# A change to a kernel

A Trainium2 kernel in Tile for eight cores. Each change is traced through the code before it is run; then its result is given, and at the end why.

## The inputs

From the reference program:

~~~python
kernel_name = 'mk_decoder_postln_d1_seqx_r2_06634d'
~~~

The reference program's inputs, by name, type and shape, before any split over the cores:

~~~text
x: bfloat16 [8, 512, 512]
ctx_2048: bfloat16 [8, 512, 1024]
mask_BxS2_fk1: bfloat16 [8, 512]
L0_attn_pos: bfloat16 [1023, 1, 512]
L0_attn_in_proj_weight: bfloat16 [1536, 512]
L0_attn_in_proj_bias: bfloat16 [1536]
L0_attn_pos_proj_weight: bfloat16 [512, 512]
L0_attn_pos_proj_bias: bfloat16 [512]
L0_attn_out_proj_weight: bfloat16 [512, 512]
L0_attn_out_proj_bias: bfloat16 [512]
L0_attn_r_w_bias: bfloat16 [16, 32]
L0_attn_r_r_bias: bfloat16 [16, 32]
L0_xattn_W_src: bfloat16 [1024, 1024]
L0_xattn_b_src: bfloat16 [1024]
L0_xattn_W_tgt: bfloat16 [512, 512]
L0_xattn_b_tgt: bfloat16 [512]
L0_xattn_W_out: bfloat16 [512, 1024]
L0_xattn_b_out: bfloat16 [512]
L0_ffn_w1: bfloat16 [2048, 512]
L0_ffn_b1: bfloat16 [2048]
L0_ffn_w2: bfloat16 [512, 2048]
L0_ffn_b2: bfloat16 [512]
~~~

## The kernel

This version passes the check below.

~~~python
import numpy as np
import ml_dtypes
import concourse.bass as bass
from concourse import mybir
from concourse.kernels.custom_comms.operand import get_peer_info
from concourse.libnrt import ArmIdentity
F32 = mybir.dt.float32
BF = mybir.dt.bfloat16
F16 = mybir.dt.float16
ALU = mybir.AluOpType
ACT = mybir.ActivationFunctionType
AX = mybir.AxisListType
ALL8 = ("core_a", "core_b", "hbm")
GROUPS = [list(range(8))]
def input_shard_spec():
    return {
        "x": (None, ALL8, None),
        "ctx_2048": (ALL8, None, None),
        "mask_BxS2_fk1": (ALL8, None),
        "L0_attn_pos_proj_bias": (ALL8,),
        "L0_attn_pos_proj_weight": (ALL8, None),
        "L0_attn_out_proj_weight": (ALL8, None),
        "L0_xattn_W_src": (ALL8, None),
        "L0_xattn_W_tgt": (ALL8, None),
        "L0_xattn_W_out": (ALL8, None),
        "L0_ffn_w1": (ALL8, None),
        "L0_ffn_w2": (None, ALL8),
    }
def _consts():
    bf = ml_dtypes.bfloat16
    ident = np.eye(128, dtype=np.float32).astype(bf)
    rel = np.zeros((128, 4, 4, 4, 8), np.float32)
    for hg in range(4):
        for h4 in range(4):
            for j in range(8):
                rel[hg * 32 + h4 * 8 + j, h4, hg, :, j] = 1.0
    ind = np.zeros((128, 128), np.float32)
    for q in range(128):
        ind[(q % 32) // 8, q] = 1.0
    neg = np.zeros((128, 16, 4, 8), np.float32)
    for p in range(4):
        neg[p] = -1e30
        neg[p, :, p, :] = 0.0
    bm = np.zeros((128, 32), np.float32)
    for h4 in range(4):
        bm[32 * h4 : 32 * h4 + 32, 8 * h4 : 8 * h4 + 8] = 1.0
    bo = np.zeros((128, 4, 8), np.float32)
    for m in range(4):
        bo[0:64, m, 2 * m] = 1.0
        bo[64:128, m, 2 * m + 1] = 1.0
    rest = np.concatenate([ind, bm, rel.reshape(128, 512), neg.reshape(128, 512), bo.reshape(128, 32)], axis=1)
    return ident, rest.astype(bf)
def kernel(tc, ins, outs):
    nc = tc.nc
    out = outs[0]
    c_ident, c_rest = _consts()
    d_ident = nc.inline_tensor(c_ident, name="c_ident")
    d_rest = nc.inline_tensor(c_rest, name="c_rest")
    from contextlib import ExitStack
    with ExitStack() as es:
        P = es.enter_context(tc.sbuf_pool(name="persist", bufs=1))
        W2 = es.enter_context(tc.sbuf_pool(name="work2", bufs=2))
        W4 = es.enter_context(tc.sbuf_pool(name="work4", bufs=4))
        PS = es.enter_context(tc.psum_pool(name="ps", bufs=3))
        PB = es.enter_context(tc.psum_pool(name="pb", bufs=2))
        PT = es.enter_context(tc.psum_pool(name="pt", bufs=1))
        def psb(name="ps"):
            return PS.tile([128, 512], F32, name=name, tag="ps")
        def psc(name="st", dt=F32):
            return PB.tile([128, 2, 512], dt, name=name, tag="st")
        wz = W2.tile([128, 512], BF, name="wz", tag="ex")
        nc.vector.memset(wz[:], 0.0)
        sel = P.tile([128, 3, 128], BF, name="sel")
        nc.vector.memset(sel[:], 0.0)
        for k in range(3):
            nc.vector.memset(sel[32 * k : 32 * k + 1, k, :], 1.0)
        rows = P.tile([128, 512], BF, name="rows")
        nc.vector.memset(rows[:], 0.0)
        b1n = P.tile([128, 128], BF, name="b1n")
        nc.vector.memset(b1n[:], 0.0)
        ones = P.tile([128, 1], BF, name="ones")
        nc.vector.memset(ones[:], 1.0)
        eps = P.tile([128, 1], F32, name="eps")
        nc.vector.memset(eps[:], 1e-5)
        warm = P.tile([1, 1], F32, name="warm")
        nc.scalar.preload_act_table_set("natural_log_exp_and_others")
        nc.scalar.activation(warm[:], eps[0:1, :], ACT.Exp)
        ident = P.tile([128, 128], BF, name="ident")
        nc.sync.dma_start(out=ident[:], in_=d_ident[:, :])
        xn = P.tile([128, 4, 512], BF, name="xn", tag="t5")
        natI = P.tile([128, 12, 512], BF, name="natI", tag="gA")
        wi = ins["L0_attn_in_proj_weight"]
        def load_i(c):
            for m in (4 * c, 4 * c + 2):
                nc.sync.dma_start(
                    out=natI[:, m : m + 2, :],
                    in_=wi[128 * m : 128 * m + 256, :].rearrange("(m p) e -> p m e", p=128),
                )
        for i in range(4):
            (nc.sync, nc.scalar)[i % 2].dma_start(
                out=xn[:, i, :],
                in_=ins["x"][:, 16 * i : 16 * i + 16, :].rearrange("t s e -> s t e"),
            )
        brow = P.tile([64, 128], BF, name="brow")
        def bload(r0, n, src, eng=None):
            (eng or nc.sync).dma_start(out=brow[r0 : r0 + n, :], in_=src.rearrange("(c p) -> c p", p=128))
        bload(0, 8, ins["L0_attn_in_proj_bias"][0:1024], nc.gpsimd)
        bload(8, 4, ins["L0_attn_r_w_bias"][:, :].rearrange("h d -> (h d)"), nc.gpsimd)
        bload(12, 4, ins["L0_attn_r_r_bias"][:, :].rearrange("h d -> (h d)"), nc.gpsimd)
        for k in range(2):
            nc.gpsimd.dma_start(
                out=brow[16:17, 64 * k : 64 * k + 64],
                in_=ins["L0_attn_pos_proj_bias"][:].rearrange("(o p) -> o p", o=1),
            )
        natP = P.tile([64, 512], BF, name="natP", tag="np")
        nc.scalar.dma_start(out=natP[:], in_=ins["L0_attn_pos_proj_weight"][:, :])
        posn = P.tile([16, 512], BF, name="posn")
        nc.scalar.dma_start(out=posn[0:15, :], in_=ins["L0_attn_pos"][0:15, :, :].rearrange("r o e -> r (o e)"))
        load_i(0)
        load_i(1)
        def row(k):
            return rows[32 * k : 32 * k + 1, :]
        def bias_mm(ps, k, **kw):
            nc.tensor.matmul(ps, sel[:, k, :], rows[:], start=True, stop=False, **kw)
        def rload(k, src, eng):
            eng.dma_start(out=row(k), in_=src.rearrange("(o p) -> o p", o=1))
        rload(0, ins["L0_attn_in_proj_bias"][1024:1536], nc.sync)
        natS = P.tile([128, 1024], BF, name="natS", tag="u4")
        nc.sync.dma_start(out=natS[:], in_=ins["L0_xattn_W_src"][:, :])
        load_i(2)
        crest = P.tile([128, 1216], BF, name="crest")
        nc.sync.dma_start(out=crest[:], in_=d_rest[:, :])
        cind = crest[:, 0:128]
        cbm = crest[:, 128:160]
        crel = crest[:, 160:672].rearrange("p (r c) -> p r c", r=4)
        cneg = crest[:, 672:1184]
        cbo = crest[:, 1184:1216].rearrange("p (m h) -> p m h", m=4)
        brow2 = P.tile([64, 128], BF, name="brow2")
        def bload2(r0, n, src):
            nc.sync.dma_start(out=brow2[r0 : r0 + n, :], in_=src.rearrange("(c p) -> c p", p=128))
        bload2(28, 4, ins["mask_BxS2_fk1"][0, :])
        bload2(0, 8, ins["L0_xattn_b_src"][:])
        bload2(8, 4, ins["L0_xattn_b_tgt"][:])
        bload2(12, 16, ins["L0_ffn_b1"][:])
        natW = P.tile([128, 3072], BF, name="natW", tag="t6")
        natC = natW[:, 0:512]
        nc.sync.dma_start(out=natC[0:64, :], in_=ins["L0_attn_out_proj_weight"][:, :])
        nc.sync.dma_start(out=natC[64:128, :], in_=ins["L0_xattn_W_tgt"][:, :])
        ctxn = P.tile([128, 4, 1024], BF, name="ctxn", tag="gC")
        nc.sync.dma_start(out=ctxn[:], in_=ins["ctx_2048"][0, :, :].rearrange("(i p) f -> p i f", p=128))
        natD = natW[:, 512:1024]
        nc.sync.dma_start(out=natD[0:64, :], in_=ins["L0_xattn_W_out"][:, 0:512])
        nc.sync.dma_start(out=natD[64:128, :], in_=ins["L0_xattn_W_out"][:, 512:1024])
        nat1 = natW[:, 1024:2048].rearrange("p (a e) -> p a e", a=2)
        nc.sync.dma_start(out=nat1, in_=ins["L0_ffn_w1"][:, :].rearrange("(a p) e -> p a e", p=128))
        nat2 = natW[:, 2048:3072].rearrange("p (d h) -> p d h", d=4)
        nc.sync.dma_start(out=nat2, in_=ins["L0_ffn_w2"][:, :].rearrange("(d p) h -> p d h", p=128))
        rload(1, ins["L0_attn_out_proj_bias"][:], nc.sync)
        rload(2, ins["L0_xattn_b_out"][:], nc.sync)
        nc.sync.dma_start(out=b1n[0:16, :], in_=ins["L0_ffn_b1"][:].rearrange("(c p) -> c p", p=128))
        b2n = P.tile([128, 512], BF, name="b2n")
        nc.sync.dma_start(out=b2n[:], in_=ins["L0_ffn_b2"][:].partition_broadcast(128))
        maskb = P.tile([128, 512], BF, name="maskb")
        nc.sync.dma_start(out=maskb[:], in_=ins["mask_BxS2_fk1"][0, :].partition_broadcast(128))
        flip = [0]
        def evac(dst, src):
            flip[0] ^= 1
            if flip[0]:
                nc.vector.tensor_copy(dst, src)
            else:
                nc.scalar.copy(dst, src)
        def tp(blocks, kind="tp"):
            pool = {"tp": PT, "st": PB, "ps": PS}[kind]
            t = pool.tile([128, len(blocks), 128], BF, name="t_" + kind, tag=kind)
            for k, b in enumerate(blocks):
                n = b.shape[0]
                nc.tensor.transpose(t[0 : b.shape[1], k, 0:n], b, ident[0:n, 0:n])
            return t
        wI = P.tile([128, 4, 1536], BF, name="wI", tag="gB")
        xT = P.tile([128, 4, 512], BF, name="xT")
        def in_t(m, kind):
            t = tp([natI[:, m, 128 * e : 128 * e + 128] for e in range(4)], kind)
            (evac if m < 8 else nc.scalar.copy)(wI[:, :, 128 * m : 128 * m + 128], t[:])
        wm = PT.tile([128, 512], F32, name="wm", tag="tp")
        for _ in range(7):
            nc.tensor.matmul(wm[:], wz[:, 0:128], wz[:], start=True, stop=True)
        for i in range(4):
            t = tp([xn[:, i, 128 * e : 128 * e + 128] for e in range(4)], ("ps", "st")[i % 2])
            evac(xT[:, :, 128 * i : 128 * i + 128], t[:])
        bt_ps = PT.tile([128, 17], BF, name="bt_ps", tag="tp")
        nc.tensor.transpose(bt_ps[:, 0:17], brow[0:17, :], ident[0:17, 0:17])
        bT = P.tile([128, 17], F32, name="bT")
        nc.vector.tensor_copy(bT[:], bt_ps[:])
        bqw = P.tile([128, 4], F32, name="bqw")
        nc.vector.tensor_tensor(bqw[:], bT[:, 0:4], bT[:, 8:12], ALU.add)
        bqr = P.tile([128, 4], F32, name="bqr")
        nc.vector.tensor_tensor(bqr[:], bT[:, 0:4], bT[:, 12:16], ALU.add)
        in_t(0, "ps")
        in_t(1, "st")
        posT = P.tile([128, 4, 16], BF, name="posT")
        t = tp([posn[0:15, 128 * e : 128 * e + 128] for e in range(4)])
        nc.vector.tensor_copy(posT[:, :, 0:15], t[:, :, 0:15])
        sP = P.tile([128, 4, 2, 64], BF, name="sP")
        t = tp([natP[:, 128 * e : 128 * e + 128] for e in range(4)])
        nc.vector.tensor_copy(sP[:, :, 0, :], t[:, :, 0:64])
        nc.scalar.copy(sP[:, :, 1, :], t[:, :, 0:64])
        pps = PS.tile([128, 16], F32, name="pps", tag="ps")
        for e in range(4):
            nc.tensor.matmul(pps[:, 0:15], sP[:, e, :, :].rearrange("p a f -> p (a f)"), posT[:, e, 0:15], start=(e == 0), stop=(e == 3))
        pmine = P.tile([128, 16], BF, name="pmine")
        nc.vector.memset(pmine[:], 0.0)
        nc.vector.tensor_scalar(pmine[:, 0:15], pps[:, 0:15], bT[:, 16:17], None, ALU.add)
        pall = P.tile([128, 8, 16], BF, name="pall")
        sSrc = P.tile([128, 8, 128], BF, name="sSrc", tag="u0")
        wSrc = P.tile([128, 8, 8, 128], BF, name="wSrc", tag="gW")
        t = tp([natS[:, 128 * f : 128 * f + 128] for f in range(8)], "st")
        nc.vector.tensor_copy(sSrc[:, 0:4, :], t[:, 0:4, :])
        nc.scalar.copy(sSrc[:, 4:8, :], t[:, 4:8, :])
        with tc.collective(replica_groups=GROUPS, shared_outs=[pall[:], wSrc[:]], sems=2) as cc:
            inc = cc.remote_dma_broadcast_einops(pall[:], pmine[:], remote_sem=cc.sems[0], repeat="R p f -> S p R f")
            inc2 = cc.remote_dma_broadcast_einops(wSrc[:], sSrc[:], remote_sem=cc.sems[1], repeat="R p e f -> S p R e f")
            cc.wait_inc(cc.sems[0], inc, acquire=[pall[:]])
            cc.wait_inc(cc.sems[1], inc2, acquire=[wSrc[:]])
        qq = P.tile([128, 2, 4, 512], BF, name="qq", tag="qq")
        qT = qq[:, 0, :, :]
        qrT = qq[:, 1, :, :]
        kT = P.tile([128, 4, 512], BF, name="kT", tag="t1")
        vS = P.tile([128, 4, 512], BF, name="vS", tag="t2")
        for m in range(4):
            if m < 2:
                in_t(m + 2, "st")
            ps = psb()
            for e in range(4):
                nc.tensor.matmul(ps[:], wI[:, e, 128 * m : 128 * m + 128], xT[:, e, :], start=(e == 0), stop=(e == 3))
            nc.scalar.activation(qT[:, m, :], ps[:], ACT.Identity, bias=bqw[:, m : m + 1])
            nc.vector.tensor_scalar(qrT[:, m, :], ps[:], bqr[:, m : m + 1], None, ALU.add)
        sO = P.tile([128, 4, 64], BF, name="sO")
        sT = P.tile([128, 4, 64], BF, name="sT")
        sD = P.tile([128, 4, 128], BF, name="sD", tag="u3")
        s1 = P.tile([128, 4, 256], BF, name="s1", tag="u1")
        s2 = P.tile([128, 2, 512], F16, name="s2", tag="u2")
        wO = P.tile([128, 8, 4, 64], BF, name="wO")
        wT = P.tile([128, 4, 8, 64], BF, name="wT")
        wD = P.tile([128, 8, 4, 128], BF, name="wD")
        w1 = P.tile([128, 8, 4, 256], BF, name="w1")
        w2 = P.tile([128, 8, 2, 512], F16, name="w2")
        for m in range(4, 8):
            in_t(m, ("ps", "st")[m % 2])
        for m in range(4):
            ps = psb()
            for e in range(4):
                nc.tensor.matmul(ps[:], wI[:, e, 512 + 128 * m : 512 + 128 * m + 128], xT[:, e, :], start=(e == 0), stop=(e == 3))
            nc.scalar.activation(kT[:, m, :], ps[:], ACT.Identity, bias=bT[:, 4 + m : 5 + m])
        bt2 = PT.tile([128, 32], BF, name="bt2", tag="tp")
        nc.tensor.transpose(bt2[:], brow2[0:32, :], ident[0:32, 0:32])
        bU = P.tile([128, 32], F32, name="bU")
        nc.vector.tensor_copy(bU[:], bt2[:])
        maskp = bU[:, 28:32]
        mdiag = P.tile([128, 4, 128], BF, name="mdiag")
        for i in range(4):
            nc.vector.tensor_scalar(mdiag[:, i, :], ident[:], maskp[:, i : i + 1], None, ALU.mult)
        cT = P.tile([128, 8, 512], BF, name="cT", tag="gD")
        V = P.tile([128, 4, 8, 65], BF, name="V")
        nc.vector.tensor_scalar(
            V[:, :, :, 64], maskp.unsqueeze(2).to_broadcast([128, 4, 8]), 0.0, None, ALU.not_equal
        )
        KT = P.tile([128, 4, 512], BF, name="KT", tag="KT")
        ctxT = P.tile([128, 4, 512], BF, name="ctxT", tag="t3")
        scale1 = float(1.0 / np.sqrt(32.0))
        pT = P.tile([128, 4, 512], BF, name="pT", tag="t4")
        sA = P.tile([128, 8, 4, 64], BF, name="sA", tag="t5")
        xA = P.tile([128, 4, 8, 64], BF, name="xA", tag="xA")
        def k_mms(m):
            ps = psb()
            mms = []
            for f in range(8):
                mms.append(lambda f=f: nc.tensor.matmul(
                    ps[:], wSrc[:, m, f, :], cT[:, f, :], start=(f == 0), stop=(f == 7), skip_group_check=True
                ))
            return ps, mms
        def k_out(m, ps):
            nc.scalar.activation(KT[:, m, :], ps[:], ACT.Identity, bias=bU[:, m : m + 1])
        def run(mms, n=99):
            for _ in range(min(n, len(mms))):
                mms.pop(0)()
        def v_proj(i):
            ps = psb()
            for f in range(8):
                nc.tensor.matmul(ps[:], cT[:, f, 128 * i : 128 * i + 128], wSrc[:, 4:8, f, :], start=(f == 0), stop=(f == 7))
            nc.scalar.copy(V[:, i, :, 0:64], ps[:].rearrange("p (h d) -> p h d", h=8))
        def vs_mms(i):
            ps = psb()
            mms = [lambda: bias_mm(ps[:], 0, skip_group_check=True)]
            for e in range(4):
                mms.append(lambda e=e: nc.tensor.matmul(
                    ps[:], xT[:, e, 128 * i : 128 * i + 128], wI[:, e, 1024:1536], start=False, stop=(e == 3), skip_group_check=True
                ))
            return ps, mms
        sps = {}
        dd, rcp, pns = {}, {}, {}
        def s_head(r):
            if r == 0:
                sps[r] = psb("sps")[:]
            elif r == 3:
                sps[r] = PT.tile([128, 512], F32, name="sps", tag="tp")[:]
            else:
                sps[r] = psc("sps")[:, 0, :]
            sp = sps[r]
            nc.tensor.matmul(sp, cind, cneg, start=True, stop=False, skip_group_check=True)
            for i in range(4):
                nc.tensor.matmul(
                    sp[:, 128 * i : 128 * i + 128], hsb[:, 128 * i : 128 * i + 128], crel[:, r, :],
                    start=False, stop=False, skip_group_check=True,
                )
        def s_tiny(r, i):
            sp = sps[r]
            for hg in range(4):
                for j in range(4):
                    tok = slice(128 * i + 32 * j, 128 * i + 32 * j + 32)
                    co = 128 * i + 32 * hg
                    nc.tensor.matmul(
                        sp[32 * j : 32 * j + 32, co : co + 32],
                        qT[32 * r : 32 * r + 32, hg, tok], kT[32 * r : 32 * r + 32, hg, tok],
                        start=False, stop=True, skip_group_check=True,
                        tile_position=(32 * r, 32 * j),
                    )
        def s_max(r):
            s3 = sps[r].rearrange("p (g k) -> p g k", k=32)
            mx = W2.tile([128, 16], F32, name="mx")
            nc.vector.tensor_reduce(mx[:], s3, AX.X, ALU.max)
            dd[r] = W4.tile([128, 16, 32], F32, name="dsub", tag="f0")
            nc.vector.tensor_tensor(dd[r][:], s3, mx[:].unsqueeze(2).to_broadcast([128, 16, 32]), ALU.subtract)
            nc.scalar.activation(dd[r][:], dd[r][:], ACT.Exp, scale=scale1)
        def s_sum(r):
            sm = W2.tile([128, 16], F32, name="sm")
            nc.vector.tensor_reduce(sm[:], dd[r][:], AX.X, ALU.add)
            rcp[r] = W4.tile([128, 16], F32, name="rs")
            nc.vector.reciprocal(rcp[r][:], sm[:])
        def s_norm(r, eng):
            pns[r] = W4.tile([128, 16, 32], BF, name="pn", tag="h0")
            eng.tensor_tensor(pns[r][:], dd[r][:], rcp[r][:].unsqueeze(2).to_broadcast([128, 16, 32]), ALU.mult)
        def s_tr(r):
            nc.vector.transpose(pT[:, r, :], pns[r][:].rearrange("p g k -> p (g k)"))
        def av_tiny(r, i):
            for hg in range(4):
                for j in range(4):
                    co = 128 * i + 32 * hg
                    ho = 128 * hg + 32 * r
                    nc.tensor.matmul(
                        ops[j // 2][32 * r : 32 * r + 32, j % 2, co : co + 32],
                        vS[32 * j : 32 * j + 32, i, ho : ho + 32],
                        pT[32 * j : 32 * j + 32, r, co : co + 32],
                        start=True, stop=True, skip_group_check=True,
                        tile_position=(32 * j, 32 * r),
                    )
        def ln_stats(r):
            st = W4.tile([128, 6], F32, name="st")
            nc.vector.bn_stats(st[:], r)
            mv = W4.tile([128, 2], F32, name="mv")
            nc.vector.bn_aggr(mv[:], st[:])
            return mv
        def ln_rstd(mv):
            rstd = W4.tile([128, 1], F32, name="rstd")
            ve = W4.tile([128, 1], F32, name="ve")
            nc.scalar.activation(ve[:], mv[:, 1:2], ACT.Ln, bias=eps[:])
            nc.scalar.activation(rstd[:], ve[:], ACT.Exp, scale=-0.5)
            return rstd
        def ln_apply(dst, r, mv, rstd, act):
            if act:
                nmr = W4.tile([128, 1], F32, name="nmr")
                nc.vector.scalar_tensor_tensor(nmr[:], mv[:, 0:1], -1.0, rstd[:], ALU.mult, ALU.mult)
                nc.scalar.activation(dst, r, ACT.Identity, bias=nmr[:], scale=rstd[:])
            else:
                nc.vector.tensor_scalar(dst, r, mv[:, 0:1], rstd[:], ALU.subtract, ALU.mult)
        def layernorm(r, dst, act=False):
            mv = ln_stats(r)
            ln_apply(dst, r, mv, ln_rstd(mv), act)
        ET = mybir.EngineType
        with tc.manual_schedule(engines={ET.PE, ET.Activation, ET.DVE}):
            for i in range(4):
                for g in range(2):
                    ps = psb("ctp")
                    for f in range(4):
                        nc.tensor.matmul(
                            ps[:, 128 * f : 128 * f + 128], ctxn[:, i, 512 * g + 128 * f : 512 * g + 128 * f + 128], mdiag[:, i, :],
                            start=True, stop=True, skip_group_check=True,
                        )
                    evac(cT[:, 4 * g : 4 * g + 4, 128 * i : 128 * i + 128], ps[:].rearrange("p (f t) -> p f t", f=4))
            psb15 = P.tile([128, 4, 15], BF, name="psb15")
            pbd = P.tile([128, 8, 4, 4, 8], BF, name="pbd")
            pav = pall[:].rearrange("p (g a) f -> p g a f", a=2)
            for a in range(2):
                nc.vector.tensor_copy(psb15[64 * a : 64 * a + 64, :, :], pav[64 * a : 64 * a + 64, :, a, 0:15])
            for i in range(8):
                nc.vector.tensor_tensor(
                    pbd[:, i, :, :, :],
                    psb15[:, :, 7 - i : 15 - i].unsqueeze(2).to_broadcast([128, 4, 4, 8]),
                    cbm.rearrange("p (h j) -> p h j", h=4).unsqueeze(1).to_broadcast([128, 4, 4, 8]),
                    ALU.mult,
                )
            tc0 = tp([natC[:, 128 * f : 128 * f + 128] for f in range(4)] + [natD[:, 128 * f : 128 * f + 128] for f in range(4)], "st")
            tc1 = tp([nat1[:, a, 128 * e : 128 * e + 128] for e in range(4) for a in range(2)])
            for m in (8, 9):
                in_t(m, "ps")
            nc.vector.tensor_copy(sO[:], tc0[:, 0:4, 0:64])
            nc.vector.tensor_copy(sT[:], tc0[:, 0:4, 64:128])
            nc.scalar.copy(sD[:], tc0[:, 4:8, :])
            s1v = s1[:].rearrange("p e (a f) -> p (e a) f", a=2)
            nc.vector.tensor_scalar(s1v[:, 0:4, :], tc1[:, 0:4, :], 256.0, None, ALU.mult)
            nc.scalar.activation(s1v[:, 4:8, :], tc1[:, 4:8, :], ACT.Copy, scale=256.0)
            in_t(10, "ps")
            hps = psc("hps")[:, 0, :]
            hv = hps.rearrange("p (s t) -> p t s", t=8)
            for hg in range(4):
                qv = qrT[:, hg, :].rearrange("p (s t) -> p t s", t=8)
                for i in range(8):
                    nc.tensor.matmul(
                        hv[32 * hg : 32 * hg + 32, i, :], pbd[:, i, hg, :, :].rearrange("p h j -> p (h j)"), qv[:, i, :], start=True, stop=True
                    )
            in_t(11, "ps")
            with tc.collective(
                replica_groups=GROUPS,
                shared_outs=[wO[:], wT[:], wD[:], w1[:]],
                sems=4,
            ) as cc:
                sends = [
                    (wO, sO, "R p e f -> S p R e f"),
                    (wT, sT, "R p e f -> S p e R f"),
                    (wD, sD, "R p e f -> S p R e f"),
                    (w1, s1, "R p e f -> S p R e f"),
                ]
                incs = []
                for k, (d, s, pat) in enumerate(sends):
                    incs.append(cc.remote_dma_broadcast_einops(d[:], s[:], remote_sem=cc.sems[k], repeat=pat))
                for k, (d, s, pat) in enumerate(sends):
                    cc.wait_inc(cc.sems[k], incs[k], acquire=[d[:]])
            hsb = P.tile([128, 512], BF, name="hsb")
            nc.vector.tensor_copy(hsb[:], hps)
            for r in range(4):
                s_head(r)
                if r == 3:
                    ps0, mms = vs_mms(0)
                for i in range(4):
                    if r == 3:
                        run(mms, 1)
                    s_tiny(r, i)
                if r < 2:
                    s_max(r)
            run(mms)
            s_sum(0)
            s_norm(0, nc.gpsimd)
            def vs(i):
                ps, mms = vs_mms(i)
                run(mms)
                nc.scalar.copy(vS[:, i, :], ps[:])
            s_max(2)
            nc.scalar.copy(vS[:, 0, :], ps0[:])
            s_sum(1)
            s_norm(1, nc.gpsimd)
            s_max(3)
            vs(1)
            s_tr(0)
            s_sum(2)
            s_norm(2, nc.gpsimd)
            vs(2)
            s_tr(1)
            s_sum(3)
            vs(3)
            ops = [psc("ops") for _ in range(2)]
            kps, mms = k_mms(0)
            for r in range(4):
                if r == 2:
                    s_norm(3, nc.vector)
                    s_tr(2)
                    s_tr(3)
                for i in range(4):
                    run(mms, 1)
                    av_tiny(r, i)
                if r == 2:
                    run(mms)
                    k_out(0, kps)
            opp = []
            for i in range(4):
                ps = psb() if i < 3 else PT.tile([128, 512], F32, name="o3", tag="tp")
                bias_mm(ps[:], 1, skip_group_check=True)
                for e in range(4):
                    nc.tensor.matmul(
                        ps[:, 128 * e : 128 * e + 128], xT[:, e, 128 * i : 128 * i + 128], ident[:],
                        start=False, stop=False, skip_group_check=True,
                    )
                opp.append(ps)
            for j in range(4):
                evac(
                    ctxT[:].rearrange("p g (i j q) -> p j i g q", i=4, j=4)[:, j, :, :, :],
                    ops[j // 2][:, j % 2, :].rearrange("p (i g q) -> p i g q", i=4, g=4),
                )
            for i in range(4):
                for e in range(4):
                    nc.tensor.matmul(opp[i][:], ctxT[:, e, 128 * i : 128 * i + 128], wO[:, :, e, :], start=False, stop=(e == 3), skip_group_check=True)
            x1s = [W4.tile([128, 512], BF, name="x1", tag="h0") for _ in range(4)]
            def x1_t(i):
                return tp([x1s[i][:, 128 * e : 128 * e + 128] for e in range(4)], "st" if i < 3 else "ps")
            def x1_out(i, t, copy):
                copy(sA[:, :, :, 16 * i : 16 * i + 16], t[:].rearrange("p e (s t) -> p t e s", t=8))
            mv0 = ln_stats(opp[0][:])
            r0 = ln_rstd(mv0)
            mv1 = ln_stats(opp[1][:])
            r1 = ln_rstd(mv1)
            ln_apply(x1s[0][:], opp[0][:], mv0, r0, False)
            ln_apply(x1s[1][:], opp[1][:], mv1, r1, True)
            t0 = x1_t(0)
            mv2 = ln_stats(opp[2][:])
            r2 = ln_rstd(mv2)
            x1_out(0, t0, nc.scalar.copy)
            t1 = x1_t(1)
            mv3 = ln_stats(opp[3][:])
            r3 = ln_rstd(mv3)
            ln_apply(x1s[2][:], opp[2][:], mv2, r2, False)
            ln_apply(x1s[3][:], opp[3][:], mv3, r3, True)
            x1_out(1, t1, nc.vector.tensor_copy)
            kps, mms = k_mms(1)
            run(mms, 4)
            t2 = x1_t(2)
            x1_out(2, t2, nc.scalar.copy)
            run(mms, 1)
            t3 = x1_t(3)
            x1_out(3, t3, nc.vector.tensor_copy)
            run(mms)
            k_out(1, kps)
            kps, mms = k_mms(2)
            run(mms)
            k_out(2, kps)
            kps, mms = k_mms(3)
            run(mms)
            k_out(3, kps)
            n2 = natW[:, 2048:3072]
            m2 = P.tile([128, 1024], F32, name="m2", tag="t4")[:]
            ss2 = P.tile([128, 1024], F32, name="ss2", tag="t2")[:]
            q2 = P.tile([128, 4, 256], F16, name="q2", tag="u4")
            nc.scalar.activation(m2, n2, ACT.Abs, scale=2.0**28)
            nc.scalar.activation(ss2, n2, ACT.Copy, scale=256.0)
            nc.gpsimd.tensor_scalar(m2, m2, 1.5 * 2.0**22, None, ALU.max)
            nc.gpsimd.tensor_tensor(ss2, ss2, m2, ALU.add)
            nc.gpsimd.tensor_tensor(q2[:].rearrange("p d h -> p (d h)"), m2, ss2, ALU.subtract)
            ident16 = P.tile([128, 128], F16, name="ident16")
            nc.vector.tensor_copy(ident16[:], ident[:])
        with tc.collective(replica_groups=GROUPS, shared_outs=[xA[:]], sems=1) as cc:
            inc = cc.remote_dma_broadcast_einops(xA[:], sA[:], remote_sem=cc.sems[0], rearrange="R p S e f -> S p e R f")
            cc.wait_inc(cc.sems[0], inc, acquire=[xA[:]])
        for i in range(4):
            v_proj(i)
        QT = P.tile([128, 4, 512], BF, name="QT", tag="t6")
        def q_proj(m):
            ps = psb()
            for e in range(4):
                nc.tensor.matmul(ps[:], wT[:, e, 2 * m : 2 * m + 2, :].rearrange("p r f -> p (r f)"), xA[:, e, :, :], start=(e == 0), stop=(e == 3))
            nc.vector.scalar_tensor_tensor(QT[:, m, :], ps[:], bU[:, 8 + m : 9 + m], maskb[:], ALU.add, ALU.mult)
        upd = P.tile([128, 4, 512], BF, name="upd", tag="t2")
        rsall = P.tile([128, 2, 4, 2, 2], F32, name="rsall")
        for half in range(2):
            for m in range(4):
                if half == 0:
                    q_proj(m)
                if half == 0 and m == 3:
                    t = PS.tile([128, 8, 128], F16, name="tp2", tag="ps")
                    for a in range(2):
                        for d in range(4):
                            nc.tensor.transpose(t[:, a * 4 + d, :], q2[:, d, 128 * a : 128 * a + 128], ident16[:])
                    nc.vector.tensor_copy(s2[:, 0, :], t[:, 0:4, :].rearrange("p a b -> p (a b)"))
                    nc.scalar.copy(s2[:, 1, :], t[:, 4:8, :].rearrange("p a b -> p (a b)"))
                    with tc.collective(replica_groups=GROUPS, shared_outs=[w2[:]], sems=1) as cc:
                        inc = cc.remote_dma_broadcast_einops(w2[:], s2[:], remote_sem=cc.sems[0], repeat="R p e f -> S p R e f")
                        cc.wait_inc(cc.sems[0], inc, acquire=[w2[:]])
                pts = []
                for kk in range(2):
                    st = psc()
                    for k in range(2):
                        kt = 2 * kk + k
                        for a in range(2):
                            hp = slice(64 * a, 64 * a + 64)
                            nc.tensor.matmul(
                                st[:, a, 256 * k : 256 * k + 256], KT[hp, m, 128 * kt : 128 * kt + 128],
                                QT[hp, m, 256 * half : 256 * half + 256], start=True, stop=True, skip_group_check=True,
                            )
                    pt = W4.tile([128, 2, 2, 256], BF, name="pt", tag="pt")
                    nc.scalar.activation(pt[:].rearrange("p a k q -> p a (k q)"), st[:], ACT.Exp, scale=0.125)
                    pts.append(pt)
                av = PT.tile([128, 2, 2, 65], F32, name="av", tag="tp")
                first = True
                for kt in range(4):
                    for a in range(2):
                        for q in range(2):
                            nc.tensor.matmul(
                                av[:, a, q, :], pts[kt // 2][:, a, kt % 2, 128 * q : 128 * q + 128], V[:, kt, 2 * m + a, :],
                                start=first, stop=(kt == 3), skip_group_check=True,
                            )
                            first = False
                rs = rsall[:, half, m, :, :]
                nc.vector.reciprocal(rs, av[:, :, :, 64])
                nc.vector.tensor_tensor(
                    upd[:, 2 * half : 2 * half + 2, 128 * m : 128 * m + 128].rearrange("p q (a d) -> p a q d", a=2),
                    av[:, :, :, 0:64], rs.unsqueeze(3).to_broadcast([128, 2, 2, 64]), ALU.mult,
                )
        rsv = rsall[:].rearrange("p h m a q -> p (h m a q)")
        okl = P.tile([128, 32], F32, name="okl")
        nc.vector.tensor_scalar(okl[:], rsv, 1e-25, None, ALU.is_ge)
        nc.vector.scalar_tensor_tensor(okl[:], rsv, 1e25, okl[:], ALU.is_le, ALU.mult)
        okc = P.tile([128, 1], BF, name="okc")
        with nc.allow_low_precision("counts up to 32"):
            nc.vector.tensor_reduce(okc[:], okl[:], AX.X, ALU.add)
        okp = PT.tile([128, 8], F32, name="okp", tag="tp")
        nc.tensor.matmul(okp[0:1, 0:1], okc[:], ones[:], start=True, stop=True)
        oki = P.tile([1, 1], mybir.dt.int32, name="oki")
        nc.vector.tensor_copy(oki[:], okp[0:1, 0:1])
        okr = nc.values_load(oki[0:1, 0:1], min_val=0, max_val=4096)
        def out_x1(i):
            ps = psb("wo")
            bias_mm(ps[:], 2, skip_group_check=True)
            for e in range(4):
                x1t = xA[:, e, 2 * i : 2 * i + 2, :].rearrange("p r f -> p (r f)")
                nc.tensor.matmul(ps[:], x1t, wD[:, :, e, 0:64], start=False, stop=False, skip_group_check=True)
                nc.tensor.matmul(ps[:, 128 * e : 128 * e + 128], x1t, ident[:], start=False, stop=False, skip_group_check=True)
            return ps
        wos = [out_x1(0), out_x1(1), out_x1(2)]
        with tc.If(okr < 4096):
            negm = P.tile([128, 512], BF, name="negm")
            nc.vector.tensor_scalar(negm[:], maskb[:], 0.0, -1e30, ALU.is_equal, ALU.mult)
            with tc.For_i(0, 4, 1) as i:
                upt = psc("ups")
                ups = upt[:, 0, :]
                qi = W2.tile([128, 4, 128], BF, name="qi", tag="ex")
                nc.vector.tensor_copy(qi[:], QT[:, :, bass.ds(i * 128, 128)])
                sums = W2.tile([128, 8], F32, name="sums")
                for hh in range(4):
                    ss = psc()
                    pes = []
                    for a in range(2):
                        h = 2 * hh + a
                        hp = slice(64 * a, 64 * a + 64)
                        nc.tensor.matmul(ss[:, a, :], qi[hp, hh, :], KT[hp, hh, :], start=True, stop=True)
                        sm_ = W4.tile([128, 512], F32, name="smask", tag="f0")
                        nmx = W4.tile([128, 1], F32, name="nmx")
                        nc.vector.tensor_tensor_reduce(
                            sm_[:], ss[:, a, :], negm[:], -0.125, 3e38, ALU.add, ALU.min, nmx[:]
                        )
                        pe = W4.tile([128, 512], BF, name="pe", tag="h0")
                        nc.scalar.activation(pe[:], sm_[:], ACT.Exp, bias=nmx[:], scale=-1.0, accum_out=sums[:, h : h + 1])
                        pes.append(pe)
                    t = tp([pe[:, 128 * k : 128 * k + 128] for pe in pes for k in range(4)])
                    pet = W4.tile([128, 8, 128], BF, name="pet", tag="pt")
                    evac(pet[:], t[:])
                    for a in range(2):
                        h = 2 * hh + a
                        for k in range(4):
                            nc.tensor.matmul(
                                ups[:, 64 * h : 64 * h + 64], pet[:, 4 * a + k, :], V[:, k, h, 0:64],
                                start=(k == 0), stop=(k == 3), skip_group_check=True,
                            )
                rs = W2.tile([128, 8], F32, name="rs3")
                nc.vector.reciprocal(rs[:], sums[:])
                nc.vector.tensor_tensor(
                    upd[:, bass.ds(i, 1), :].rearrange("p o (h d) -> p (o h) d", h=8), ups.rearrange("p (h d) -> p h d", h=8),
                    rs[:].unsqueeze(2).to_broadcast([128, 8, 64]), ALU.mult,
                )
        fins = [
            natI[:, 0:8, :],
            wI[:].rearrange("p a b -> p (a b)")[:, 0:4096].rearrange("p (r f) -> p r f", r=8),
            ctxn[:].rearrange("p a b -> p (a b)").rearrange("p (r f) -> p r f", r=8),
            cT[:],
        ]
        updT = P.tile([128, 4, 512], BF, name="updT", tag="t1")
        x2 = P.tile([128, 4, 512], BF, name="x2", tag="t3")
        x2T = P.tile([128, 4, 512], BF, name="x2T", tag="t4")
        for i in range(4):
            t = tp([upd[:, i, 128 * e : 128 * e + 128] for e in range(4)], "st")
            nc.vector.tensor_tensor(
                updT[:, :, 128 * i : 128 * i + 128], t[:], bU[:, 4:8].unsqueeze(2).to_broadcast([128, 4, 128]), ALU.add
            )
            ps = wos[i] if i < 3 else out_x1(i)
            for e in range(4):
                nc.tensor.matmul(ps[:], updT[:, e, 128 * i : 128 * i + 128], wD[:, :, e, 64:128], start=False, stop=(e == 3), skip_group_check=True)
            layernorm(ps[:], x2[:, i, :], act=True)
            t = tp([x2[:, i, 128 * e : 128 * e + 128] for e in range(4)])
            evac(x2T[:, :, 128 * i : 128 * i + 128], t[:])
        b1a = P.tile([128, 16], F32, name="b1a")
        nc.vector.tensor_scalar(b1a[:], bU[:, 12:28], 256.0, None, ALU.mult)
        b1b = P.tile([128, 16], F32, name="b1b")
        nc.vector.tensor_scalar(b1b[:], bU[:, 12:28], 2.0**28, None, ALU.mult)
        row16 = P.tile([128, 512], F16, name="row16", tag="np")
        nc.gpsimd.tensor_copy(row16[:], b2n[:])
        nc.vector.tensor_scalar(b1n[:], b1n[:], 256.0, None, ALU.mult)
        hq = P.tile([128, 16, 512], F16, name="hq", tag="gW")
        def quant(dst, ra, rb):
            nc.vector.scalar_tensor_tensor(ra, rb, 2.0**22, ra, ALU.max, ALU.add)
            nc.vector.scalar_tensor_tensor(dst, rb, 2.0**22, ra, ALU.max, ALU.subtract)
        def ffn1(t0, nt, per, groups, wide):
            for g in groups:
                st = psc("f1")
                ra = P.tile([128, 2, per, nt], F32, name=f"ra{t0}_{g}", tag=("t5", "t6")[g % 2])
                rb = P.tile([128, 2, per, nt], F32, name=f"rb{t0}_{g}", tag=("qq", "KT")[g % 2])
                for b in range(2 * per):
                    c = 2 * per * g + b
                    dst = st[:, b // per, nt * (b % per) : nt * (b % per) + nt]
                    if wide:
                        nc.tensor.matmul(
                            dst, b1n[:], ident[:, c : c + 1].to_broadcast([128, nt]), start=True, stop=False,
                            skip_group_check=True,
                        )
                    for e in range(4):
                        nc.tensor.matmul(
                            dst, w1[:, c // 2, e, 128 * (c % 2) : 128 * (c % 2) + 128], x2T[:, e, t0 : t0 + nt],
                            start=(e == 0 and not wide), stop=(e == 3), skip_group_check=True,
                        )
                if wide:
                    nc.scalar.activation(ra[:], st[:].rearrange("p a (b t) -> p a b t", b=per), ACT.Relu)
                    nc.scalar.activation(rb[:], st[:].rearrange("p a (b t) -> p a b t", b=per), ACT.Relu, scale=2.0**20)
                else:
                    for b in range(2 * per):
                        c = 2 * per * g + b
                        src = st[:, b // per, nt * (b % per) : nt * (b % per) + nt]
                        nc.scalar.activation(ra[:, b // per, b % per, :], src, ACT.Relu, bias=b1a[:, c : c + 1])
                        nc.scalar.activation(
                            rb[:, b // per, b % per, :], src, ACT.Relu, bias=b1b[:, c : c + 1], scale=2.0**20
                        )
                quant(
                    hq[:, 2 * per * g : 2 * per * g + 2 * per, t0 : t0 + nt],
                    ra[:].rearrange("p a b t -> p (a b) t"), rb[:].rearrange("p a b t -> p (a b) t"),
                )
        def ffn2(i):
            ps = psb() if i < 3 else PT.tile([128, 512], F32, name="f2l", tag="tp")
            for c in range(16):
                nc.tensor.matmul(ps[:], hq[:, c, 128 * i : 128 * i + 128], w2[:, c // 2, c % 2, :], start=(c == 0), stop=(c == 15))
            o16 = W4.tile([128, 512], F16, name="o16", tag="h0")
            nc.vector.scalar_tensor_tensor(o16[:], ps[:], 2.0**-16, row16[:], ALU.mult, ALU.add)
            r3 = W4.tile([128, 512], F32, name="r3", tag="f0")
            nc.vector.tensor_tensor(r3[:], o16[:], x2[:, i, :], ALU.add)
            layernorm(r3[:], fins[i][:, 0, :], act=i < 3)
        def ffn2_last():
            halves = [psb("f2a"), PT.tile([128, 512], F32, name="f2b", tag="tp")]
            for h in range(2):
                for c in range(16):
                    nc.tensor.matmul(
                        halves[h][:, 0:256], hq[:, c, 384:512], w2[:, c // 2, c % 2, 256 * h : 256 * h + 256],
                        start=(c == 0), stop=(c == 15),
                    )
            o16 = W4.tile([128, 512], F16, name="o16", tag="h0")
            r3 = W4.tile([128, 512], F32, name="r3", tag="f0")
            st = W4.tile([128, 2, 6], F32, name="st2")
            for h in range(2):
                hc = slice(256 * h, 256 * h + 256)
                nc.vector.scalar_tensor_tensor(o16[:, hc], halves[h][:, 0:256], 2.0**-16, row16[:, hc], ALU.mult, ALU.add)
                nc.vector.tensor_tensor(r3[:, hc], o16[:, hc], x2[:, 3, hc], ALU.add)
                nc.vector.bn_stats(st[:, h, :], r3[:, hc])
            mv = W4.tile([128, 2], F32, name="mv")
            nc.vector.bn_aggr(mv[:], st[:])
            rstd = ln_rstd(mv)
            for h in range(2):
                hc = slice(256 * h, 256 * h + 256)
                ln_apply(fins[3][:, 0, hc], r3[:, hc], mv, rstd, h == 1)
        place = {arm.logical: arm.pa for arm in (ArmIdentity(k, n=128) for k in range(128))}
        def to_first(cc, i, h=None):
            hc = slice(0, 512) if h is None else slice(256 * h, 256 * h + 256)
            k = i if h is None else i + h
            for arm in tc.SwitchCoreId([mybir.EngineType.Pool], n=128):
                rank = arm.logical % 8
                first = arm.logical - rank
                if rank:
                    peer = get_peer_info(arm.pa, place[first])
                    cc.remote_dma(
                        fins[i][:, rank, hc], fins[i][:, 0, hc], remote_sem=cc.sems[k],
                        pid=peer.peer_pid, routing_id=peer.peer_routing_id, dma_engine_mask=peer.peer_dma_mask,
                    )
                else:
                    total = sum(
                        get_peer_info(place[first + r], place[first]).peer_dma_mask.bit_count() for r in range(1, 8)
                    )
                    if i == 0:
                        cc.wait_entry_barrier(synchronizes=[fins[0]])
                    cc.wait_inc(cc.sems[k], total, acquire=[fins[i][:, :, hc]])
            nc.sync.dma_start(out=out[:, 128 * i : 128 * i + 128, hc].rearrange("r p f -> p r f"), in_=fins[i][:, :, hc])
        ffn1(0, 384, 1, range(8), False)
        with tc.collective(replica_groups=GROUPS, shared_outs=fins, sems=5) as cc:
            ffn2(0)
            ffn1(384, 128, 4, (0,), True)
            to_first(cc, 0)
            ffn2(1)
            ffn1(384, 128, 4, (1,), True)
            to_first(cc, 1)
            with tc.manual_schedule(engines={ET.PE, ET.Activation, ET.DVE}):
                ffn2(2)
                ffn2_last()
            to_first(cc, 2)
            to_first(cc, 3, 0)
            to_first(cc, 3, 1)
~~~

## The check

Each version is built for the chip and then run in the instruction-level simulator with its race detector on. The run must end, and the outputs must be finite and agree with the reference within bounds. A version can fail by a data race, a semaphore race, a deadlock, NaN or inf, wrong values, a read of memory that it has not written, or a refusal by the build. The simulator fills memory that was never written with NaN and refuses most reads of bytes that still belong to an earlier tile. Tile gives a tile its slot at its first write; tiles of one tag take their slots in the order in which the code first writes them, while other ready work may be reordered; a deadlock over slots is found when the kernel is built.

## Change 1, to the kernel above

~~~diff
--- before.py
+++ after.py
@@ -614,14 +614,14 @@
         nc.vector.tensor_copy(oki[:], okp[0:1, 0:1])
         okr = nc.values_load(oki[0:1, 0:1], min_val=0, max_val=4096)
         def out_x1(i):
-            ps = psb("wo")
-            bias_mm(ps[:], 2, skip_group_check=True)
+            ps = psb("wo")[:] if i < 3 else psc("wo")[:, 0, :]
+            bias_mm(ps, 2, skip_group_check=True)
             for e in range(4):
                 x1t = xA[:, e, 2 * i : 2 * i + 2, :].rearrange("p r f -> p (r f)")
-                nc.tensor.matmul(ps[:], x1t, wD[:, :, e, 0:64], start=False, stop=False, skip_group_check=True)
+                nc.tensor.matmul(ps, x1t, wD[:, :, e, 0:64], start=False, stop=False, skip_group_check=True)
                 nc.tensor.matmul(ps[:, 128 * e : 128 * e + 128], x1t, ident[:], start=False, stop=False, skip_group_check=True)
             return ps
-        wos = [out_x1(0), out_x1(1), out_x1(2)]
+        wos = [out_x1(i) for i in range(4)]
         with tc.If(okr < 4096):
             negm = P.tile([128, 512], BF, name="negm")
             nc.vector.tensor_scalar(negm[:], maskb[:], 0.0, -1e30, ALU.is_equal, ALU.mult)
@@ -676,10 +676,10 @@
             nc.vector.tensor_tensor(
                 updT[:, :, 128 * i : 128 * i + 128], t[:], bU[:, 4:8].unsqueeze(2).to_broadcast([128, 4, 128]), ALU.add
             )
-            ps = wos[i] if i < 3 else out_x1(i)
+            ps = wos[i]
             for e in range(4):
-                nc.tensor.matmul(ps[:], updT[:, e, 128 * i : 128 * i + 128], wD[:, :, e, 64:128], start=False, stop=(e == 3), skip_group_check=True)
-            layernorm(ps[:], x2[:, i, :], act=True)
+                nc.tensor.matmul(ps, updT[:, e, 128 * i : 128 * i + 128], wD[:, :, e, 64:128], start=False, stop=(e == 3), skip_group_check=True)
+            layernorm(ps, x2[:, i, :], act=True)
             t = tp([x2[:, i, 128 * e : 128 * e + 128] for e in range(4)])
             evac(x2T[:, :, 128 * i : 128 * i + 128], t[:])
         b1a = P.tile([128, 16], F32, name="b1a")
@@ -693,7 +693,7 @@
         def quant(dst, ra, rb):
             nc.vector.scalar_tensor_tensor(ra, rb, 2.0**22, ra, ALU.max, ALU.add)
             nc.vector.scalar_tensor_tensor(dst, rb, 2.0**22, ra, ALU.max, ALU.subtract)
-        def ffn1(t0, nt, per, groups, wide):
+        def ffn1(t0, nt, per, groups, wide, late=None):
             for g in groups:
                 st = psc("f1")
                 ra = P.tile([128, 2, per, nt], F32, name=f"ra{t0}_{g}", tag=("t5", "t6")[g % 2])
@@ -722,10 +722,14 @@
                         nc.scalar.activation(
                             rb[:, b // per, b % per, :], src, ACT.Relu, bias=b1b[:, c : c + 1], scale=2.0**20
                         )
-                quant(
+                args = (
                     hq[:, 2 * per * g : 2 * per * g + 2 * per, t0 : t0 + nt],
                     ra[:].rearrange("p a b t -> p (a b) t"), rb[:].rearrange("p a b t -> p (a b) t"),
                 )
+                if late is None:
+                    quant(*args)
+                else:
+                    late.append(args)
         def ffn2(i):
             ps = psb() if i < 3 else PT.tile([128, 512], F32, name="f2l", tag="tp")
             for c in range(16):
@@ -784,9 +788,12 @@
             ffn1(384, 128, 4, (0,), True)
             to_first(cc, 0)
             ffn2(1)
-            ffn1(384, 128, 4, (1,), True)
+            late = []
+            ffn1(384, 128, 4, (1,), True, late)
             to_first(cc, 1)
             with tc.manual_schedule(engines={ET.PE, ET.Activation, ET.DVE}):
+                for args in late:
+                    quant(*args)
                 ffn2(2)
                 ffn2_last()
             to_first(cc, 2)
~~~

### Trace

1. The hunks, in order.
 - `out_x1`: `ps` becomes an access pattern, from `psb("wo")[:]` for i < 3 and from `psc("wo")[:, 0, :]` for i = 3. The fourth accumulator moves from tag "ps" (pool PS, bufs=3) to tag "st" (pool PB, bufs=2).
 - `wos = [out_x1(i) for i in range(4)]`: the fourth call moves ahead of `with tc.If(okr < 4096)`.
 - The update loop takes `wos[i]` for every i, and `ps` replaces `ps[:]`.
 - `ffn1` gains `late=None`. With a list it stores the operands of `quant` instead of issuing it.
 - The tail passes `late` to the group 1 call of the wide `ffn1` and runs the stored `quant` first in the manual schedule block.

2. PSUM sizes. A "ps" tile is 512 fp32, which is 2048 bytes or one bank, so three slots take 3 banks. A "st" tile is `[128, 2, 512]` F32, 4096 bytes or two banks, so two slots take 4. PT takes 1. That is 8 banks, all that the Trainium skill gives a partition. The change adds no slot, so the space sum is unchanged and the build has no size to refuse.

3. Operands of the new accumulator. `psc("wo")[:, 0, :]` is `[128, 512]` F32 inside one bank of the slot. `bias_mm(ps, 2, ...)` writes all 512 columns with `start=True`, and the following matmuls use `start=False` on that same bank. Nothing else uses half 1 of the tile. `ps[:, 128 * e : 128 * e + 128]` slices the access pattern legally, and `layernorm(ps, ...)` reads one PSUM input. The accumulation itself is sound.

4. How long does `wos[3]` hold its slot? Its first write is `bias_mm`, before the If. Its last accessors are the `updT` matmuls at i = 3 and `layernorm(ps, x2[:, 3, :], act=True)`, both after the If. The slot is therefore held from before the conditional to the end of the update loop. Could its first write slide behind the If? Tiles of one tag are first written in code order, and the conditional body writes "st" tiles later in the code, so `wos[3]` takes its slot first.

5. "st" tiles before that point. In the attention loop each `st = psc()` is freed after its `nc.scalar.activation(pt..., st[:], ACT.Exp)`. The last pair, half 1, m 3, kk 0 and 1, is read by those activations and released without depending on `wos`. So `wos[3]` gets slot 0, say, and slot 1 becomes free.

6. The conditional body uses tag "st" for two kinds of tile: `upt = psc("ups")` once per trip and `ss = psc()` once per hh. Run by hand, trip i = 0, with one slot available:
 - hh = 0: `ups` is only created, with no write yet. The first write is `nc.tensor.matmul(ss[:, a, :], ...)`, so even if `ss` may be first it takes slot 1. It is read by `tensor_tensor_reduce` for a = 0 and 1, then is released.
 - Still hh = 0: `nc.tensor.matmul(ups[:, 64 * h : 64 * h + 64], ...)` first writes `upt`, which takes slot 1.
 - hh = 1: the new `ss` needs a "st" slot. Slot 0 belongs to `wos[3]`, and slot 1 to `upt`.

7. Does either holder let go before hh = 1 proceeds? `upt` is written again at hh = 1, 2 and 3, and read by the final `nc.vector.tensor_tensor(upd[:, bass.ds(i, 1), :]...)`. Those writes consume `pet`, which comes from `pe`, which comes from `ss` of the same hh. So `upt` cannot be released until the `ss` of hh = 1 to 3 have run. `wos[3]` is released only by instructions after the If, and the If is scheduled as one discrete unit, so nothing outside can be interleaved into it. The `ss` of hh = 1 waits for `upt` or `wos[3]`, and both wait for it. This is a cycle.

8. Does it matter that the branch may not be taken at run time? `okr` counts to 4096 when all rows are good, and then the body is skipped. The slots are nevertheless assigned while the kernel is built, and a deadlock over slots is found there, taken or not. Before the change the body had both "st" slots: `ss` and `upt` fitted together, since the three earlier `wos` tiles sit in PS, which the body does not use. The `tp` in the body draws on PT.

9. The update loop after the If: `tp(..., "st")` would use the remaining slot, one at a time, and each is freed by the `updT` add. At i = 3, `t` and `wos[3]` together make two. No trouble here by itself.

10. The deferred `quant`. Group 1 uses `ra` tag "t6" and `rb` tag "KT", both written by the two Relu activations in `ffn1`. `quant` later reads them and writes `hq[:, 8:16, 384:512]`. The only readers of those columns are in `ffn2_last`, `hq[:, c, 384:512]`, which follows in the code. No later tile with tag "t6" or "KT" is written in between. `ffn2(2)` reads `hq[:, c, 256:384]`, unaffected. The list is a Python value consumed once. The quant on the vector engine waits for the activations through the tracked dependencies, with no wait removed. This hunk only reorders work.

11. Weighing. The deferred `quant` and the access pattern changes close. The moved fourth accumulator leaves one "st" slot in a conditional body that needs two live "st" tiles from hh = 1 on. The cycle does not depend on scheduling choices or data, and is met during the build, ahead of any simulated run. The forecast is a deadlock over the slots of tag "st".

Verdict before the run: it deadlocks (chance of passing: 4 in 100).

### Result

The version deadlocked.

~~~text
concourse.bass_interp.DeadlockException: Deadlock detected!
Tile st_1759 (needed by I-1740, BassTileConditionalBlock from kernel.py::625) is waiting for a slot of tag 'st' (without tag= or offset=, a tile's tag is its name) of pool 'pb' (bufs=2); only 1 of that tag's slots is held (by wo_1730), but this control-flow block can't start until as many are free as its body uses.
If the tiles on a line above must be live at the same time, raise bufs= for their tag or give some of them another tag.
Core 0, ins I-1894, InstMatmult from kernel.py::177 deadlocked waiting for instruction I-1889, InstTensorTensor from kernel.py::661 to complete in instruction I-1894
Core 0, ins I-1894, InstMatmult from kernel.py::177 deadlocked waiting for instruction I-1856, InstMatmult from kernel.py::640 to start in instruction I-1894
Core 0, ins I-1895, InstMatmult from kernel.py::177 deadlocked waiting for instruction I-1889, InstTensorTensor from kernel.py::661 to complete in instruction I-1895
Core 0, ins I-1895, InstMatmult from kernel.py::177 deadlocked waiting for instruction I-1856, InstMatmult from kernel.py::640 to start in instruction I-1895
Core 0, ins I-1895, InstMatmult from kernel.py::177 deadlocked waiting for instruction I-1894, InstMatmult from kernel.py::177 to start in instruction I-1895
Core 0, ins I-1896, InstMatmult from kernel.py::177 deadlocked waiting for instruction I-1894, InstMatmult from kernel.py::177 to start in instruction I-1896
Core 0, ins I-1897, InstMatmult from kernel.py::177 deadlocked waiting for instruction I-1889, InstTenso
~~~

## Trying a fix

Steps 6 and 7 found it: `wo_1730` is `wos[3]`, and `st_1759` is a body tile that conditional block I-1740 reserves in pool 'pb' (bufs=2) before starting. The body must live on one "st" slot; its unused half 1 of `upt` can hold the scores.

~~~diff
--- before.py
+++ after.py
@@ -633,14 +633,14 @@
                 sums = W2.tile([128, 8], F32, name="sums")
                 for hh in range(4):
-                    ss = psc()
+                    ss = upt[:, 1, :]
                     pes = []
                     for a in range(2):
                         h = 2 * hh + a
                         hp = slice(64 * a, 64 * a + 64)
-                        nc.tensor.matmul(ss[:, a, :], qi[hp, hh, :], KT[hp, hh, :], start=True, stop=True)
+                        nc.tensor.matmul(ss, qi[hp, hh, :], KT[hp, hh, :], start=True, stop=True)
                         sm_ = W4.tile([128, 512], F32, name="smask", tag="f0")
                         nmx = W4.tile([128, 1], F32, name="nmx")
                         nc.vector.tensor_tensor_reduce(
-                            sm_[:], ss[:, a, :], negm[:], -0.125, 3e38, ALU.add, ALU.min, nmx[:]
+                            sm_[:], ss, negm[:], -0.125, 3e38, ALU.add, ALU.min, nmx[:]
                         )
                         pe = W4.tile([128, 512], BF, name="pe", tag="h0")
~~~

The body now creates one "st" tile per trip, so `wos[3]` and `upt` fill the two slots and no size grows. Scores and `ups` lie in separate banks, so `start=True` on one spares the other. Both values of `a` share a bank, but each score matmul must wait for the previous `tensor_tensor_reduce`, which also separates their row tiles. The remaining risk is a fault hidden behind the build, in the deferred `quant` or the loop's slot count; it looks small. Chance of passing: 87 in 100.

The patched version passed the check.

The patch cures the fault and keeps both parts of the change. Passing confirms the slot count; it does not show that the `okr` branch ran with the new score layout, nor prove the deferred `quant` alone, and nothing ran on a chip. It gives up the separate banks of the two score matmuls in the conditional body.

## Why change 1 failed

The rule comes from the message: a control-flow block cannot start until as many slots of a tag are free as its body uses. A tile written before the block and last used after it by instructions that depend on the block, as `wos[3]` is through `upd`, keeps its slot throughout, and its release cannot be reached while the block waits. Before the change the only PSUM tiles that crossed the If were the three "ps" accumulators, and the body takes no tile of tag "ps", so both "st" slots were left for it.

On a chip. The build stops while the instructions are being ordered, so no program exists and nothing reaches a chip.

The trace in hindsight. The forecast was right. Steps 4 and 7 decided it: the slot is held from before the If to the end of the update loop, while the If is scheduled as one unit. Step 6 is false where it says `ss` "takes slot 1" and that `upt` then "takes slot 1", and so is step 7's "The `ss` of hh = 1 waits for `upt` or `wos[3]`": no tile of the body receives a slot, because the block does not start. The count of two live tiles in the body stands.

To carry over. When a change opens a tile before a control-flow block and closes it after, count the slots of its tag that the block's body uses for tiles first written in it, even if the branch is never taken: the block starts only when that many are free.
